# A change to a kernel

A Trainium2 kernel in raw Bass. Each change is traced through the code before it is run; then its result is given, and at the end why.

## The inputs

From the reference program:

~~~python
kernel_name = 'mk_metaformer_d1_conv_nchw1024_r4_504821'
~~~

The reference program's inputs, by name, type and shape:

~~~text
x: float32 [8, 256, 16, 16]
L0_conv_w1: float32 [8, 8]
L0_conv_b1: float32 [8]
L0_conv_gn_gamma: float32 [8]
L0_conv_gn_beta: float32 [8]
L0_conv_w_dw: float32 [8, 1, 3, 3]
L0_conv_b_dw: float32 [8]
L0_conv_w_pw: float32 [8, 8]
L0_conv_b_pw: float32 [8]
L0_conv_w_fp: float32 [8, 8]
L0_conv_b_fp: float32 [8]
L0_ffn_Wg: float32 [256, 8]
L0_ffn_W1: float32 [8, 256, 1024]
L0_ffn_b1: float32 [8, 1024]
L0_ffn_W2: float32 [8, 1024, 256]
L0_ffn_b2: float32 [8, 256]
~~~

## The kernel

This version passes the check below. Parts that the changes do not touch are left out, as marked.

~~~python
from contextlib import ExitStack
import numpy as np
import concourse.bass as bass
from concourse import mybir
ALU = mybir.AluOpType
ACT = mybir.ActivationFunctionType
AX_X = mybir.AxisListType.X
F32 = mybir.dt.float32
F16 = mybir.dt.float16
I32 = mybir.dt.int32
U32 = mybir.dt.uint32
P = 128
B, C, H, W = 8, 256, 16, 16
PX = H * W
NTOK = B * PX
NBLK = NTOK // P
CG = 8
HALVES = C // P
NT = B * HALVES
PAD = H + 2
KW = W // 2 + 1
NF = H * KW
NMIX = 2 * NF + H + W
TAPS = 3
E, F, TOP_K = 8, 1024, 2
DC, FC = C // P, F // P
SLOTS_MOST = NTOK * TOP_K
TILES = SLOTS_MOST // P + E - 1
TCOL = TILES + 1
TROWS = NTOK + P
EPS_C, EPS_G = 1e-6, 1e-5
XS, WS, HS, GS = 64.0, 256.0, 16.0, 16384.0
LOW = -3e38
PIECE = DC * F
EXPERT = 4 * PIECE
EARLY = 4
NSTG = 2
POOL_SPLITS = (0, 2, 4, 6, 8, 12)
DVE_SPLITS = tuple(n for n in range(2 * E) if n not in POOL_SPLITS)
UNROLL = 4
LEAD = 3
PEELED = 4
ROUNDS = (TILES - PEELED - 1) // UNROLL
TINY = 1e-30
def _columns(widths):
    at, out = 0, {}
    for name, n in widths:
        out[name] = slice(at, at + n)
        at += n
    return out, at
CONST, NCONST = _columns([("ident", P), ("blocks", P), ("resize", H), ("own", CG),
# ... lines 52 to 54 left out
PAR, NPAR = _columns([("w1", CG), ("wpw", CG), ("wdw", 9), ("b1", 1), ("gamma", 1), ("beta", 1),
                      ("bdw", 1), ("bpw", 1), ("bfp", 1), ("betarow", CG), ("wfp", CG * CG),
                      ("bpwrow", P), ("wg", HALVES * E), ("b1e", E * FC)])
def build(nc, x_tok, x_chan, const, const16, params, w1, w2, b2, out):
    with ExitStack() as ctx:
        def sb(name, shape, dt=F32):
            return ctx.enter_context(nc.sbuf_tensor(name, shape, dt))
        def sem(name):
            return ctx.enter_context(nc.semaphore(name))
        xn_rows = nc.dram_tensor("xn_rows", [TROWS, 2 * C], F16, kind="Internal").ap()
        wt = sb("wt", [P, E * EXPERT + NSTG * 2 * PIECE], F16)
        late = wt[:, EARLY * EXPERT:].bitcast(F32)
        stg = late[:, 2 * (E - EARLY) * PIECE:].rearrange("p (s n) -> p s n", n=PIECE)
        xln_tok = late[:, 0:NBLK * C].rearrange("p (k c) -> p k c", c=C)
        x_cm = late[:, 0:NT * PX].rearrange("p (t n) -> p t n", n=PX)
# ... lines 70 to 88 left out
        def view(at, n, dt=F32):
            v = fb[:, at:at + n]
            return v if dt is F32 else v.bitcast(dt)
# ... lines 92 to 113 left out
        eps_c, eps_g = eps[:, 0:1], eps[:, 1:2]
# ... lines 115 to 120 left out
        wgc = sb("wgc", [P, HALVES, E])
# ... lines 122 to 137 left out
        tmv = sb("tmv", [P, NBLK, 2])
        trs = sb("trs", [P, NBLK])
# ... lines 140 to 146 left out
        slot = sb("slot", [P, NBLK, E])
# ... lines 148 to 159 left out
        ps = ctx.enter_context(nc.psum_tensor("ps", [P, 8, 512], F32))
        QB, WB = [6, 7], [0, 1]
        xT_ps = ps[:, 0, 0:256].bitcast(F16)
        def h_ps(s):
            return ps[:, 1 + 2 * s:3 + 2 * s, :].rearrange("p b n -> p (b n)")
        def y_ps(s):
            return ps[:, 5 + s, :]
        const_in = sem("const_in")
        x_in = [sem(f"x_in{i}") for i in range(4)]
        stg_in = [sem(f"stg_in{i}") for i in range(NSTG)]
        raw_in = [sem(f"raw_in{i}") for i in range(2 * (E - EARLY))]
        b2_in = sem("b2_in")
        b2_step = sem("b2_step")
        xcm_in = sem("xcm_in")
        spare_set = sem("spare_set")
        t_out = sem("t_out")
        xn_out = [sem(f"xn_out{i}") for i in range(2)]
        hi_done = sem("hi_done")
        scaled_done = sem("scaled_done")
        pool_lo = sem("pool_lo")
        dve_lo = sem("dve_lo")
        dve_step = sem("dve_step")
        pad_zero = sem("pad_zero")
# ... lines 183 to 188 left out
        var_t = sem("var_t")
        dev_t = sem("dev_t")
# ... lines 191 to 196 left out
        fm_done = sem("fm_done")
# ... lines 198 to 212 left out
        z_done = sem("z_done")
        zt_done = sem("zt_done")
        t_done = sem("t_done")
        xn_done = sem("xn_done")
        xhi_done = sem("xhi_done")
        xlo_done = sem("xlo_done")
        logit_mm = sem("logit_mm")
# ... lines 220 to 226 left out
        b2_done = sem("b2_done")
# ... lines 228 to 242 left out
        def wpiece(n, part):
            at = (n // 2) * EXPERT
            if n % 2 == 0:
                return wt[:, at + part * PIECE:at + (part + 1) * PIECE]
            return wt[:, at + 2 * PIECE:at + EXPERT].rearrange("p (f v d) -> p f v d", f=FC, v=2)[:, :, part, :]
        def raw(n):
            k = n - 2 * EARLY
            return stg[:, n % NSTG, :] if k < 0 else late[:, (k + NSTG) * PIECE:(k + NSTG + 1) * PIECE]
        def wait_lo(engine, n):
            if n in POOL_SPLITS:
                engine.wait_ge(pool_lo, POOL_SPLITS.index(n) + 1)
            else:
                engine.wait_ge(dve_lo, DVE_SPLITS.index(n) + 1)
        def slot_of(u):
            return u if u < 4 else u % 2
        def staged(n):
            return raw(n) if n % 2 == 0 else raw(n).rearrange("p (f d) -> p f d", f=FC)
        w1_dram = w1.rearrange("e (c p) f -> e p c f", p=P)
        w2_dram = w2.rearrange("e (c p) d -> e p c d", p=P)
        out_rows = out[0:NTOK, :].rearrange("(k p) c -> p k c", p=P)
# ... lines 263 to 267 left out
        def moe(engine, step):
            for n in range(PEELED):
                step(0, n)
            with engine.Fori(0, ROUNDS) as j:
                for n in range(PEELED, PEELED + UNROLL):
                    step(j, n)
            for n in range(PEELED + UNROLL * ROUNDS, TILES):
                step(0, n)
        block = ctx.enter_context(nc.Block())
        @block.sync
        def _(sp):
            sp.dma_start(x_t := xt[:, 0:4, :], x_dram[:, 0:4, :]).then_inc(x_in[0], 16)
            sp.dma_start(par[:, :], params).then_inc(const_in, 16)
            sp.dma_start(cst[:, :], const).then_inc(const_in, 16)
            sp.dma_start(c16[:, :], const16).then_inc(const_in, 16)
            for q in range(1, 4):
                sp.dma_start(xt[:, 4 * q:4 * q + 4, :], x_dram[:, 4 * q:4 * q + 4, :]).then_inc(x_in[q], 16)
            for row in (0, 32):
                sp.dma_start(b2f[row:row + 1, :], b2).then_inc(b2_in, 16)
            sp.wait_ge(b2_zero, 2)
            sp.dma_start(xn_rows[NTOK:TROWS, :], zrow).then_inc(spare_set, 16)
            sp.dma_start(out[NTOK:TROWS, :], zrow.bitcast(F32)).then_inc(spare_set, 16)
            def load(n, arrived):
                src = (w1_dram if n % 2 == 0 else w2_dram)[n // 2]
                dst = raw(n).rearrange("p (c f) -> p c f", c=DC if n % 2 == 0 else FC)
                sp.dma_start(dst, src).then_inc(arrived, 16)
            def free(n):
                sp.wait_ge(hi_done, n + 1)
                wait_lo(sp, n)
            def load_after(n):
                free(n - NSTG)
                load(n, stg_in[n % NSTG])
            for n in range(NSTG):
                load(n, stg_in[n])
            load_after(2)
            sp.wait_ge(dft_done, NT)
            sp.wait_ge(tr_done, B)
            sp.dma_start(x_cm, x_chan.rearrange("b (a p) n -> p (b a) n", p=P)).then_inc(xcm_in, 16)
            load_after(3)
            load_after(4)
            def rows_out(b):
                sp.wait_ge(xhi_done, 2 * b + 2)
                sp.wait_ge(xlo_done, 2 * b + 2)
                sp.dma_start(xn_dram[:, 2 * b:2 * b + 2, :], xrow[:, b % 2]).then_inc(xn_out[b % 2], 16)
            for b in range(B):
                sp.wait_ge(t_done, b + 1)
                sp.dma_start(out_rows[:, 2 * b:2 * b + 2, :], xt[:, 2 * b:2 * b + 2, :]).then_inc(t_out, 16)
                if b < 3:
                    load_after(5 + b)
                elif b < 7:
                    rows_out(b - 3)
            sp.wait_ge(logit_mm, 1)
            for n in range(2 * EARLY, 2 * E):
                if n >= 2 * E - NSTG:
                    free(n - 2 * (E - EARLY))
                load(n, raw_in[n - 2 * EARLY])
            for b in range(4, B):
                rows_out(b)
        @block.gpsimd
        def _(pool):
            nc.gpsimd.memset(late[:, NBLK * C:NBLK * C + NT * PAD * PAD], 0.0).then_inc(pad_zero, 1)
            nc.gpsimd.memset(b2c[:, :], 0.0).then_inc(b2_zero, 1)
            nc.gpsimd.memset(zrow, 0.0).then_inc(b2_zero, 1)
            nc.gpsimd.memset(fb[:, 1824:2848], 0.0)
            nc.gpsimd.memset(fb[:, 0:1024], 0.0).then_inc(pad_zero, 1)
            g = nc.gpsimd
            pool.wait_ge(pad_zero, 2)
            pool.wait_ge(b2_step, 2)
            g.tensor_tensor(out=b2c[32:33, :], in0=b2f[32:33, :], in1=b2hi[32:33, :], op=ALU.subtract)\
                .then_inc(b2_done, 1)
            def split_lo(n):
                if n == 0:
                    pool.wait_ge(b2_done, 1)
                pool.wait_ge(scaled_done, POOL_SPLITS.index(n) + 1)
                g.tensor_tensor(out=wpiece(n, 1), in0=staged(n), in1=wpiece(n, 0), op=ALU.subtract)\
                    .then_inc(pool_lo, 1)
            def rows_lo(b):
                for k in (2 * b, 2 * b + 1):
                    pool.wait_ge(xhi_done, k + 1)
                    g.tensor_tensor(out=xrow[:, b % 2, k % 2, C:2 * C], in0=xn[:, k % 2, :],
                                    in1=xrow[:, b % 2, k % 2, 0:C], op=ALU.subtract).then_inc(xlo_done, 1)
            split_lo(0)
            for t in range(NT):
                pool.wait_ge(gate_sig, t // CG + 1)
                if t == 0:
                    pool.wait_ge(tr_copied, B)
                g.tensor_tensor(
                    out=gated[:, t].rearrange("p (h w) -> p h w", w=W), in0=xln_pad[:, t, 1:1 + H, 1:1 + W],
                    in1=sg[:, t, 0:H].unsqueeze(2).broadcast_to([P, H, W]), op=ALU.mult).then_inc(gate_row, 1)
            for u in range(NT // 2):
                if u == 0:
                    pool.wait_ge(fm_done, 1)
                if u >= 2:
                    pool.wait_ge(map_done, u - 1)
                for s in range(2):
                    t = 2 * u + s
                    g.tensor_tensor(
                        out=rf[:, u % 2, s * PX:(s + 1) * PX].rearrange("p (i j) -> p i j", j=W),
                        in0=cc("resize").unsqueeze(2).broadcast_to([P, H, W]),
                        in1=fm[:, t, :].unsqueeze(1).broadcast_to([P, H, W]), op=ALU.mult).then_inc(rf_done, 1)
                if u in (1, 3):
                    split_lo({1: 2, 3: 4}[u])
                if u >= 6:
                    rows_lo(u - 6)
            rows_lo(2)
            split_lo(6)
            for b in range(3, 6):
                rows_lo(b)
            split_lo(8)
            rows_lo(6)
            rows_lo(7)
            split_lo(12)
            pool.wait_ge(table_done, 1)
            pool.wait_ge(spare_set, 32)
            pool.wait_ge(t_out, 16 * B)
            for s in range(2):
                pool.wait_ge(xn_out[s], 16 * (B // 2))
            def gather(j, n):
                i, g = UNROLL * j + n, n % UNROLL
                if n >= UNROLL:
                    pool.wait_ge(xT_mm, i - (UNROLL - 1))
                copied, count = (gather_index, i - (UNROLL - 1)) if n >= UNROLL else (first_index, n + 1)
                nc.gpsimd.tensor_copy(idxc[:, g:g + 1], idx[:, bass.ds(i, 1)]).then_inc(copied, 1)
                pool.wait_ge(table_done, 1)
                pool.wait_ge(copied, count)
                nc.gpsimd.indirect_dma_start(
                    out=xg[:, g, :], out_offset=None, in_=xn_rows,
                    in_offset=bass.IndirectOffsetOnAxis(ap=idxc[:, g:g + 1].bitcast(U32), axis=0),
                ).then_inc(g_in[g], 16)
# ... lines 397 to 409 left out
            def step(j, n):
                if n >= LEAD:
                    add(j, n - LEAD)
                if not isinstance(j, int) or n + LEAD < TILES:
                    gather(j, n + LEAD)
# ... lines 415 to 417 left out
            for n in range(TILES - LEAD, TILES):
                add(0, n)
            pool.wait_ge(add_out, 16 * TILES)
        @block.scalar
        def _(act):
            pieces = [0]
            def split_hi():
                n = pieces[0]
                pieces[0] += 1
                if n < 2 * EARLY:
                    act.wait_ge(stg_in[n % NSTG], 16 * (n // NSTG + 1))
                else:
                    act.wait_ge(raw_in[n - 2 * EARLY], 16)
                k = n - 2 * EARLY
                if k >= NSTG:
                    wait_lo(act, n - NSTG)
                elif k >= 0:
                    act.wait_ge(logit_mm, 1)
                    act.wait_ge(zt_done, B)
                nc.scalar.activation(wpiece(n, 0), staged(n), ACT.Copy, scale=WS).then_inc(hi_done, 1)
                if n in POOL_SPLITS:
                    act.wait_ge(hi_done, n + 1)
                    nc.scalar.activation(raw(n), raw(n), ACT.Copy, scale=WS).then_inc(scaled_done, 1)
            def deviation(dst, var, eps, done):
                nc.scalar.activation(dst, var, ACT.Sqrt, bias=eps[:, 0:1]).then_inc(done, 1)
            act.wait_ge(eps_set, 1)
            for b in range(2):
# ... lines 445 to 449 left out
            for b in range(B):
# ... lines 451 to 462 left out
                if b == 1:
                    act.wait_ge(b2_in, 32)
                    act.wait_ge(b2_zero, 2)
                    nc.scalar.activation(b2c[0:1, :], b2f[0:1, :], ACT.Copy, scale=WS)
                    nc.scalar.activation(b2hi[32:33, :], b2f[32:33, :], ACT.Copy, scale=WS).then_inc(b2_step, 1)
                    act.wait_ge(b2_step, 1)
                    nc.scalar.activation(b2f[32:33, :], b2f[32:33, :], ACT.Copy, scale=WS).then_inc(b2_step, 1)
                if b in (3, 4):
                    split_hi()
            def shift(u):
                act.wait_ge(taps_mm, u + 1)
                if u >= 4:
                    act.wait_ge(map_done, u - 3 if u < 6 else u - 1)
                for r in range(TAPS):
                    q = slice(32 * r, 32 * r + 32)
                    src, dst, n = max(r - 1, 0), max(1 - r, 0), H - abs(r - 1)
                    a = nc.scalar.activation(
                        shifted[slot_of(u)][q, :].rearrange("p (t h w) -> p t h w", t=2, w=W)[:, :, dst:dst + n, :],
                        ps[q, QB[u % 2], :].rearrange("p (t h w) -> p t h w", t=2, w=W)[:, :, src:src + n, :],
                        ACT.Copy)
                a.then_inc(shift_done, 1)
            act.wait_ge(gate_mm, 1)
            for g in range(2):
                n = NT // 2
                nc.scalar.activation(sg[:, g * n:(g + 1) * n, :],
                                     ps[:, 4, g * 256:(g + 1) * 256].rearrange("p (t n) -> p t n", t=n),
                                     ACT.Sigmoid, bias=col("b1"), scale=1.0 / H).then_inc(gate_sig, 1)
            shift(0)
            act.wait_ge(exp_in, 2)
            nc.scalar.activation(s2r[:, 1, :], s2r[:, 0, :], ACT.Exp).then_inc(exp_done, 1)
            shift(1)
            act.wait_ge(mag_done, NT)
            nc.scalar.activation(mag, mag, ACT.Sqrt).then_inc(root_done, 1)
            shift(2)
            shift(3)
# ... lines 498 to 500 left out
            def sigmoids(u):
                act.wait_ge(map_done, u + 1)
                for t in (2 * u, 2 * u + 1):
                    if t == 0:
                        act.wait_ge(coef_done, 5)
                    if t >= 2:
                        act.wait_ge(z_done, t - 1)
                    nc.scalar.activation(sig[:, t % 2, :], ps[:, WB[u % 2], (t % 2) * PX:(t % 2 + 1) * PX],
                                         ACT.Sigmoid, bias=bias[:, t:t + 1]).then_inc(sig_done, 1)
            def rows_hi(b):
                for k in (2 * b, 2 * b + 1):
                    act.wait_ge(xn_done, k + 1)
                    if k % 2 == 0 and b >= 2:
                        act.wait_ge(xn_out[b % 2], 16 * (b // 2))
                    nc.scalar.activation(xrow[:, b % 2, k % 2, 0:C], xn[:, k % 2, :], ACT.Copy).then_inc(xhi_done, 1)
            def deviations(u):
                act.wait_ge(var_t, u - 1)
                for n in (u - 3, u - 2):
                    deviation(trs[:, 2 * n:2 * n + 2], tmv[:, 2 * n:2 * n + 2, 1], eps_g, dev_t)
            for u in range(B):
                sigmoids(u)
                if u in (0, 1, 4, 5):
                    shift(u + 4 if u < 2 else u + 2)
                if u in (3, 5, 7):
                    deviations(u)
                if u >= 4:
                    rows_hi(u - 4)
                if u in (1, 2, 3, 5, 6):
                    split_hi()
            deviations(B + 1)
            rows_hi(4)
            act.wait_ge(logit_done, 1)
            nc.scalar.activation(sgl[:, :, :], lg[:, :, :], ACT.Sigmoid).then_inc(sigl_done, 1)
            rows_hi(5)
            split_hi()
            split_hi()
            rows_hi(6)
            rows_hi(7)
            for _ in range(2 * (E - EARLY) - 2):
                split_hi()
            act.wait_ge(table_done, 1)
            def step(j, n):
                i, s = UNROLL * j + n, n % 2
                e = act.value_load(texp[0:1, bass.ds(i, 1)], min_val=0, max_val=E - 1)
                act.wait_ge(l1_mm, i + 1)
                if n >= 2:
                    act.wait_ge(h_done, i - 1)
                for f in range(FC):
                    a = nc.scalar.activation(hid[:, s, f * P:(f + 1) * P], h_ps(s)[:, f * P:(f + 1) * P],
                                             ACT.Gelu_apprx_tanh,
                                             bias=par[:, bass.ds(e * FC + (PAR["b1e"].start + f), 1)],
                                             scale=1.0 / (XS * WS))
                a.then_inc(gelu_done, 1)
            moe(act, step)
        @block.tensor
        def _(pe):
# ... lines 557 to 587 left out
            def taps(u):
                if u >= 2:
                    pe.wait_ge(shift_done, u - 1)
                for k in range(TAPS):
                    m = pe.matmul(ps[0:96, QB[u % 2], :], tapw[:, k, :],
                                  xln_pad[:, 2 * u:2 * u + 2, 1:1 + H, k:k + W],
                                  start=(k == 0), stop=(k == TAPS - 1))
                m.then_inc(taps_mm, 1)
# ... lines 596 to 618 left out
            pe.wait_ge(gate_sig, 2)
            for k in range(NBLK):
                for a in range(HALVES):
                    pe.matmul(ps[:, 4, k * E:(k + 1) * E], x_cm[:, k // 2 * 2 + a, k % 2 * P:(k % 2 + 1) * P],
                              wgc[:, a, :], start=(k == 0 and a == 0), stop=False, skip_group_check=True)
            taps(4)
            pe.wait_ge(small_ready, 5)
            pe.matmul(ps[:, 5, 288:288 + NT], cc("blocks"), bterm[:, :], start=True, stop=True).then_inc(small_mm, 1)
            taps(5)
            def back(b):
# ... lines 629 to 675 left out
            def turn(j, n):
                g = n % UNROLL
                pe.wait_ge(g_in[g], 16 * (j + n // UNROLL) + 16)
                for c in range(4):
                    m = pe.transpose(xT_ps[:, c * P:(c + 1) * P], xg[:, g, c * P:(c + 1) * P], ident16)
                m.then_inc(xT_mm, 1)
            expert = [pe.alloc_register(f"expert{n}") for n in range(UNROLL)]
            def load_expert(j, n):
                pe.reg_load(expert[n % UNROLL], texp[0:1, bass.ds(UNROLL * j + n, 1)])
            def step(j, n):
                i, s = UNROLL * j + n, n % 2
                one, two = n < TILES, n >= 2
                if one:
                    e1 = pe.snap(expert[n % UNROLL], min_val=0, max_val=E - 1)
                if two:
                    e2 = pe.snap(expert[(n - 2) % UNROLL], min_val=0, max_val=E - 1)
                if n < 2:
                    pe.wait_ge(xT_done, i + 1)
                else:
                    pe.wait_ge(h_done, i - 1)
                for f in range(FC):
                    for c in range(DC if one else 0):
                        dst = h_ps(s)[:, f * P:(f + 1) * P]
                        hi = wt[:, bass.ds(e1 * EXPERT + (c * F + f * P), P)]
                        lo = wt[:, bass.ds(e1 * EXPERT + (PIECE + c * F + f * P), P)]
                        pe.matmul(dst, hi, xT[:, s, c * P:(c + 1) * P], start=(c == 0 and f % 4 == 0), stop=False,
                                  skip_group_check=True)
                        pe.matmul(dst, hi, xT[:, s, (2 + c) * P:(3 + c) * P], start=False, stop=False,
                                  skip_group_check=True)
                        m = pe.matmul(dst, lo, xT[:, s, c * P:(c + 1) * P], start=False, stop=(c == DC - 1),
                                      skip_group_check=True)
                        if (f, c) == (FC - 1, DC - 1):
                            m.then_inc(l1_mm, 1)
                    if two:
                        w = wt[:, bass.ds(e2 * EXPERT + (2 * PIECE + f * 2 * C), 2 * C)]
                        hi = wt[:, bass.ds(e2 * EXPERT + (2 * PIECE + f * 2 * C), C)]
                        pe.matmul(y_ps(s), hhi[:, s, f * P:(f + 1) * P], w, start=(f == 0), stop=False)
                        pe.matmul(y_ps(s)[:, 0:C], hlo[:, s, f * P:(f + 1) * P], hi, start=False, stop=False)
                    if f == 1 and (not isinstance(j, int) or n + 1 < TILES):
                        turn(j, n + 1)
                    if f == FC // 2 and (not isinstance(j, int) or n + 1 < TILES):
                        load_expert(j, n + 1)
                if two:
                    pe.matmul(y_ps(s)[:, 0:C], c16[:, C16["bias"]], b2c[:, bass.ds(e2 * C, C)],
                              start=False, stop=True).then_inc(l2_mm, 1)
# ... lines 721 to 726 left out
        def _(dve):
            v = nc.vector
            steps = [0]
            def link(ins):
                steps[0] += 1
                ins.then_inc(dve_step, 1)
                dve.wait_ge(dve_step, steps[0])
            def split_lo(n):
                dve.wait_ge(hi_done, n + 1)
                v.scalar_tensor_tensor(out=wpiece(n, 1), in0=staged(n), scalar=WS, in1=wpiece(n, 0),
                                       op0=ALU.mult, op1=ALU.subtract).then_inc(dve_lo, 1)
            def diag(dst, row):
                return v.tensor_tensor(out=dst.rearrange("p (g c) -> p g c", c=CG),
                                       in0=cc("blocks").rearrange("p (g c) -> p g c", c=CG),
                                       in1=row.unsqueeze(1).broadcast_to([P, P // CG, CG]), op=ALU.mult)
# ... lines 742 to 745 left out
            def stats_c(b):
                if b % 2 == 0:
                    dve.wait_ge(x_in[b // 2], 16)
                for k in (2 * b, 2 * b + 1):
                    ins = v.bn_stats(bn6[:, k, :], xt[:, k, :])
                link(ins)
                for k in (2 * b, 2 * b + 1):
                    ins = v.bn_aggr(mv[:, k, :], bn6[:, k, :])
                ins.then_inc(var_c, 1)
            def norm_c(b):
                dve.wait_ge(dev_c, b + 1)
                link(v.reciprocal(rstd[:, 2 * b:2 * b + 2], rstd[:, 2 * b:2 * b + 2]))
                for k in (2 * b, 2 * b + 1):
                    ins = v.tensor_scalar(xln_tok[:, k, :], xt[:, k, :], mv[:, k, 0:1], rstd[:, k:k + 1],
                                          ALU.subtract, ALU.mult)
                ins.then_inc(ln_done, 1)
            def power(t):
                dve.wait_ge(sq_done, t + 1)
                if t == 0:
                    dve.wait_ge(spare_set, 32)
                v.scalar_tensor_tensor(out=mag[:, t, :], in0=sq[:, t % 2, 0:NF], scalar=TINY, in1=sq[:, t % 2, NF:2 * NF],
                                       op0=ALU.max, op1=ALU.add).then_inc(mag_done, 1)
# ... lines 768 to 809 left out
                norm_c(b)
                power(2 * (b - 2))
                power(2 * (b - 2) + 1)
            for b in (B - 2, B - 1):
                power(2 * b)
                power(2 * b + 1)
            dve.wait_ge(tr_copied, B)
            link(v.tensor_reduce(out=tot[:, :], in_=rc[:, :, 0:H], axis=AX_X, op=ALU.add))
            v.tensor_copy(r3[:, :, 1:2], tot[:, :].unsqueeze(2))
            v.tensor_tensor(out=r3[:, :, 0:1], in0=tot[:, :].unsqueeze(2), in1=rc[:, :, H - 1:H], op=ALU.subtract)
# ... lines 820 to 834 left out
            def gate(t):
                dve.wait_ge(gate_row, t + 1)
                gv = gated[:, t].rearrange("p (h w) -> p h w", w=W)
                v.tensor_tensor(out=gv, in0=gv, in1=sg[:, t, H:H + W].unsqueeze(1).broadcast_to([P, H, W]),
                                op=ALU.mult).then_inc(gated_done, 1)
# ... lines 840 to 873 left out
            def weigh(t):
                if t >= 4:
                    dve.wait_ge(map_done, t // 2 - 1)
                v.tensor_scalar(coefw[:, t % 4, :], cc("blocks"), coef[:, t:t + 1], None, ALU.mult).then_inc(coef_done, 1)
            dve.wait_ge(dve_step, steps[0])
            for t in range(4):
                weigh(t)
            dve.wait_ge(small_mm, 4)
            v.tensor_scalar(bias[:, :], ps[:, 5, 288:288 + NT], col("bfp"), None, ALU.add).then_inc(coef_done, 1)
            split_lo(1)
            def apply_gate(t):
                dve.wait_ge(sig_done, t + 1)
                v.tensor_tensor(out=z[:, t, :].rearrange("p (h w) -> p h w", w=W), in0=inner(t, 1)[:, 0],
                                in1=sig[:, t % 2, :].rearrange("p (h w) -> p h w", w=W), op=ALU.mult).then_inc(z_done, 1)
            def add_x(b):
                dve.wait_ge(zt_done, b + 1)
                v.tensor_tensor(out=xt[:, 2 * b:2 * b + 2, :], in0=ps[:, 2 + b % 2, :].rearrange("p (k c) -> p k c", c=C),
                                in1=xt[:, 2 * b:2 * b + 2, :], op=ALU.add).then_inc(t_done, 1)
            def stats_t(b):
                dve.wait_ge(t_done, b + 1)
                for k in (2 * b, 2 * b + 1):
                    ins = v.bn_stats(bn6[:, k, :], xt[:, k, :])
                link(ins)
                for k in (2 * b, 2 * b + 1):
                    ins = v.bn_aggr(tmv[:, k, :], bn6[:, k, :])
                ins.then_inc(var_t, 1)
            def invert(b, n):
                dve.wait_ge(dev_t, b + n)
                at = slice(2 * b, 2 * (b + n))
                link(v.reciprocal(trs[:, at], trs[:, at]))
                link(v.tensor_scalar(trs64[:, at], trs[:, at], XS, None, ALU.mult))
            def norm_t(b):
                for k in (2 * b, 2 * b + 1):
                    if k >= 2:
                        dve.wait_ge(xlo_done, k - 1)
                        dve.wait_ge(xhi_done, k - 1)
                    v.tensor_scalar(xn[:, k % 2, :], xt[:, k, :], tmv[:, k, 0:1], trs64[:, k:k + 1],
                                    ALU.subtract, ALU.mult).then_inc(xn_done, 1)
            for b in range(B + 2):
# ... lines 913 to 918 left out
                if b >= 2:
                    add_x(b - 2)
                    stats_t(b - 2)
                if 4 <= b < B:
                    invert(b - 4, 1)
                    norm_t(b - 4)
                if b in (2, 4, 7):
                    split_lo({2: 3, 4: 5, 7: 7}[b])
            invert(4, 2)
            norm_t(4)
            invert(6, 2)
            dve.wait_ge(logit_mm, 1)
            link(v.tensor_tensor(out=lg[:, :, :], in0=ps[:, 4, 0:NBLK * E].rearrange("p (k e) -> p k e", e=E),
                                 in1=trs[:, :].unsqueeze(2).broadcast_to([P, NBLK, E]), op=ALU.mult))
# ... lines 933 to 944 left out
                                           op0=ALU.mult, op1=ALU.add).then_inc(logit_done, 1)
                    dve.wait_ge(logit_done, 1)
            v.tensor_tensor(out=sel16[:, :, :], in0=pick[:, 0], in1=pick[:, 1], op=ALU.add).then_inc(sel_done, 1)
            norm_t(5)
            dve.wait_ge(prefix_mm, 1)
            link(v.tensor_copy(cnt[:, :], ps[:, 5, NBLK * E:(NBLK + 1) * E]))
            over = view(2176, E * NBLK).rearrange("p (e k) -> p e k", k=NBLK)
# ... lines 952 to 955 left out
            link(v.tensor_tensor(out=low, in0=cc("before").rearrange("p (e j) -> p e j", j=E),
                                 in1=tcnt[:, 0, :].unsqueeze(1).broadcast_to([P, E, E]), op=ALU.mult))
# ... lines 958 to 976 left out
            link(v.tensor_scalar(place16[:, 2], psum_pick[:, :, 1, :], GS, None, ALU.mult))
            link(v.scalar_tensor_tensor(out=place16[:, 3], in0=psum_pick[:, :, 1, :], scalar=GS, in1=place16[:, 2],
                                        op0=ALU.mult, op1=ALU.subtract))
            dve.wait_ge(t_out, 16 * B)
            flat = lambda n: place16[:, n].rearrange("p a k -> p (a k)")
            by_tile = lambda x: x.unsqueeze(2).broadcast_to([P, 2 * NBLK, TCOL])
            v.tensor_tensor(out=hot, in0=c16[:, C16["iota"]].unsqueeze(1).broadcast_to([P, 2 * NBLK, P]),
                            in1=flat(0).unsqueeze(2).broadcast_to([P, 2 * NBLK, P]), op=ALU.is_equal)
# ... lines 985 to 988 left out
                ins = v.tensor_tensor(out=pay[:, half, 1, :], in0=pay[:, half, 0, :],
                                      in1=tok16[:, :].unsqueeze(2).broadcast_to([P, NBLK, TCOL]), op=ALU.mult)
            ins.then_inc(hot_done, 1)
            norm_t(6)
            link(v.tensor_tensor(out=texpf[:, :, :], in0=cc("tiles").unsqueeze(2).broadcast_to([P, TCOL, E]),
                                 in1=tcnt[:, 2, :].unsqueeze(1).broadcast_to([P, TCOL, E]), op=ALU.is_ge))
            link(v.tensor_reduce(out=texpc[:, :], in_=texpf[:, :, :], axis=AX_X, op=ALU.add))
            v.tensor_scalar(texp[:, :], texpc[:, :], float(E - 1), None, ALU.min)
            norm_t(7)
            dve.wait_ge(table_mm, 1)
            link(v.tensor_scalar(found[:, :], ps[:, 7, TCOL:2 * TCOL], cc("spare"), None, ALU.add))
            v.scalar_tensor_tensor(out=idx[:, :], in0=ps[:, 7, 0:TCOL], scalar=cc("minusrow"), in1=found[:, :],
                                   op0=ALU.mult, op1=ALU.add).then_inc(table_done, 1)
            for n in (2, 3):
                ins = v.tensor_tensor(out=pay[:, :, n, :], in0=pay[:, :, 0, :], in1=by_tile(flat(n)), op=ALU.mult)
            ins.then_inc(hot_done, 1)
            for n in DVE_SPLITS[EARLY:]:
                split_lo(n)
            dve.wait_ge(table_mm, 2)
            unscale = 1.0 / (GS * WS * HS)
            link(v.tensor_scalar(gates[:, :], ps[:, 6, 0:TCOL], unscale, None, ALU.mult))
            link(v.scalar_tensor_tensor(out=gates[:, :], in0=ps[:, 6, TCOL:2 * TCOL], scalar=unscale, in1=gates[:, :],
                                        op0=ALU.mult, op1=ALU.add))
            def rows_T(j, n):
                i, s = UNROLL * j + n, n % 2
                dve.wait_ge(xT_mm, i + 1)
                if n >= 2:
                    dve.wait_ge(l1_mm, i - 1)
                v.tensor_copy(xT[:, s, :], xT_ps).then_inc(xT_done, 1)
            def halves(j, n):
                i, s = UNROLL * j + n, n % 2
                dve.wait_ge(gelu_done, i + 1)
                if n >= 2:
                    dve.wait_ge(l2_mm, i - 1)
                v.tensor_scalar(hhi[:, s, :], hid[:, s, :], HS, None, ALU.mult).then_inc(hhi_done, 1)
                dve.wait_ge(hhi_done, i + 1)
                v.scalar_tensor_tensor(out=hlo[:, s, :], in0=hid[:, s, :], scalar=HS, in1=hhi[:, s, :],
                                       op0=ALU.mult, op1=ALU.subtract).then_inc(h_done, 1)
            def scaled(j, n):
                i, s = UNROLL * j + n, n % 2
                gate = gates[:, bass.ds(i, 1)]
                dve.wait_ge(l2_mm, i + 1)
                if n >= 2:
                    dve.wait_ge(add_out, 16 * i - 16)
                v.tensor_scalar(yb[:, s, :], y_ps(s)[:, C:2 * C], gate, None, ALU.mult).then_inc(ylo_done, 1)
                dve.wait_ge(ylo_done, i + 1)
                v.scalar_tensor_tensor(out=yb[:, s, :], in0=y_ps(s)[:, 0:C], scalar=gate, in1=yb[:, s, :],
                                       op0=ALU.mult, op1=ALU.add).then_inc(y_done, 1)
            def step(j, n):
                if not isinstance(j, int) or n + 1 < TILES:
                    rows_T(j, n + 1)
                if n >= 1:
                    halves(j, n - 1)
                if n >= 2:
                    scaled(j, n - 2)
# ... lines 1044 to 1086 left out
def kernel(**inputs):
# ... lines 1088 to 1094 left out
    par[:, PAR["w1"]] = np.tile(g["w1"].T, (n, 1))
    par[:, PAR["wpw"]] = np.tile(g["w_pw"].T, (n, 1))
    par[:, PAR["wdw"]] = np.tile(g["w_dw"].reshape(CG, 9), (n, 1))
    for name, key in (("b1", "b1"), ("gamma", "gn_gamma"), ("beta", "gn_beta"), ("bdw", "b_dw"), ("bpw", "b_pw"), ("bfp", "b_fp")):
        par[:, PAR[name]] = np.tile(g[key][:, None], (n, 1))
    par[:, PAR["betarow"]] = g["gn_beta"][None, :]
    par[:, PAR["wfp"]] = g["w_fp"].reshape(1, -1)
    par[:, PAR["bpwrow"]] = np.tile(g["b_pw"], n)[None, :]
# ... lines 1103 to 1114 left out
    aps = [nc.dram_tensor(k, v.shape, mybir.dt.from_np(v.dtype), kind="ExternalInput").ap() for k, v in arrays.items()]
    out = nc.dram_tensor("out", (TROWS, C), F32, kind="ExternalOutput").ap()
# ... lines 1117 to 1121 left out
~~~

## The check

Each version is built for the chip and then run in the instruction-level simulator with its race detector on. The run must end, and the outputs must be finite and agree with the reference within bounds. A version can fail by a data race, a semaphore race, a deadlock, NaN or inf, wrong values, a read of memory that it has not written, or a refusal by the build. The simulator fills memory that was never written with NaN and refuses most reads of bytes that still belong to an earlier tile.

## Change 1, to the kernel above

~~~diff
--- before.py
+++ after.py
@@ -35,8 +35,9 @@
 EXPERT = 4 * PIECE
 EARLY = 4
 NSTG = 2
-POOL_SPLITS = (0, 2, 4, 6, 8, 12)
-DVE_SPLITS = tuple(n for n in range(2 * E) if n not in POOL_SPLITS)
+ORDER = (1, 0, 3, 2, 5, 7, 4, 6, 8, 9, 15, 10, 11, 12, 13, 14)
+POOL_SPLITS = (0, 2, 4, 8, 10, 12)
+DVE_SPLITS = tuple(n for n in ORDER if n not in POOL_SPLITS)
 UNROLL = 4
 LEAD = 3
 PEELED = 4
@@ -167,7 +168,6 @@
         const_in = sem("const_in")
         x_in = [sem(f"x_in{i}") for i in range(4)]
         stg_in = [sem(f"stg_in{i}") for i in range(NSTG)]
-        raw_in = [sem(f"raw_in{i}") for i in range(2 * (E - EARLY))]
         b2_in = sem("b2_in")
         b2_step = sem("b2_step")
         xcm_in = sem("xcm_in")
@@ -176,6 +176,7 @@
         xn_out = [sem(f"xn_out{i}") for i in range(2)]
         hi_done = sem("hi_done")
         scaled_done = sem("scaled_done")
+        x_logit_mm = sem("x_logit_mm")
         pool_lo = sem("pool_lo")
         dve_lo = sem("dve_lo")
         dve_step = sem("dve_step")
@@ -245,18 +246,17 @@
             if n % 2 == 0:
                 return wt[:, at + part * PIECE:at + (part + 1) * PIECE]
             return wt[:, at + 2 * PIECE:at + EXPERT].rearrange("p (f v d) -> p f v d", f=FC, v=2)[:, :, part, :]
-        def raw(n):
-            k = n - 2 * EARLY
-            return stg[:, n % NSTG, :] if k < 0 else late[:, (k + NSTG) * PIECE:(k + NSTG + 1) * PIECE]
+        def splits(n):
+            return (POOL_SPLITS, 0) if n in POOL_SPLITS else (DVE_SPLITS, 1)
+        def wait_hi(engine, n):
+            engine.wait_ge(hi_done, ORDER.index(n) + 1)
         def wait_lo(engine, n):
-            if n in POOL_SPLITS:
-                engine.wait_ge(pool_lo, POOL_SPLITS.index(n) + 1)
-            else:
-                engine.wait_ge(dve_lo, DVE_SPLITS.index(n) + 1)
+            engine.wait_ge(pool_lo if n in POOL_SPLITS else dve_lo, splits(n)[0].index(n) + 1)
         def slot_of(u):
             return u if u < 4 else u % 2
         def staged(n):
-            return raw(n) if n % 2 == 0 else raw(n).rearrange("p (f d) -> p f d", f=FC)
+            piece = stg[:, splits(n)[1], :]
+            return piece if n % 2 == 0 else piece.rearrange("p (f d) -> p f d", f=FC)
         w1_dram = w1.rearrange("e (c p) f -> e p c f", p=P)
         w2_dram = w2.rearrange("e (c p) d -> e p c d", p=P)
         out_rows = out[0:NTOK, :].rearrange("(k p) c -> p k c", p=P)
@@ -287,24 +287,20 @@
             sp.wait_ge(b2_zero, 2)
             sp.dma_start(xn_rows[NTOK:TROWS, :], zrow).then_inc(spare_set, 16)
             sp.dma_start(out[NTOK:TROWS, :], zrow.bitcast(F32)).then_inc(spare_set, 16)
-            def load(n, arrived):
+            def load(n):
+                shared, slot = splits(n)
+                if n != shared[0]:
+                    wait_lo(sp, shared[shared.index(n) - 1])
                 src = (w1_dram if n % 2 == 0 else w2_dram)[n // 2]
-                dst = raw(n).rearrange("p (c f) -> p c f", c=DC if n % 2 == 0 else FC)
-                sp.dma_start(dst, src).then_inc(arrived, 16)
-            def free(n):
-                sp.wait_ge(hi_done, n + 1)
-                wait_lo(sp, n)
-            def load_after(n):
-                free(n - NSTG)
-                load(n, stg_in[n % NSTG])
-            for n in range(NSTG):
-                load(n, stg_in[n])
-            load_after(2)
+                dst = stg[:, slot, :].rearrange("p (c f) -> p c f", c=DC if n % 2 == 0 else FC)
+                sp.dma_start(dst, src).then_inc(stg_in[slot], 16)
+            for n in ORDER[0:6]:
+                load(n)
             sp.wait_ge(dft_done, NT)
             sp.wait_ge(tr_done, B)
             sp.dma_start(x_cm, x_chan.rearrange("b (a p) n -> p (b a) n", p=P)).then_inc(xcm_in, 16)
-            load_after(3)
-            load_after(4)
+            for n in ORDER[6:10]:
+                load(n)
             def rows_out(b):
                 sp.wait_ge(xhi_done, 2 * b + 2)
                 sp.wait_ge(xlo_done, 2 * b + 2)
@@ -312,17 +308,12 @@
             for b in range(B):
                 sp.wait_ge(t_done, b + 1)
                 sp.dma_start(out_rows[:, 2 * b:2 * b + 2, :], xt[:, 2 * b:2 * b + 2, :]).then_inc(t_out, 16)
-                if b < 3:
-                    load_after(5 + b)
-                elif b < 7:
-                    rows_out(b - 3)
-            sp.wait_ge(logit_mm, 1)
-            for n in range(2 * EARLY, 2 * E):
-                if n >= 2 * E - NSTG:
-                    free(n - 2 * (E - EARLY))
-                load(n, raw_in[n - 2 * EARLY])
-            for b in range(4, B):
+                if b in (1, 2, 3):
+                    load({1: 15, 2: 10, 3: 11}[b])
+            for b in range(B):
                 rows_out(b)
+                if b in (0, 1, 6):
+                    load({0: 12, 1: 13, 6: 14}[b])
         @block.gpsimd
         def _(pool):
             nc.gpsimd.memset(late[:, NBLK * C:NBLK * C + NT * PAD * PAD], 0.0).then_inc(pad_zero, 1)
@@ -335,9 +326,10 @@
             pool.wait_ge(b2_step, 2)
             g.tensor_tensor(out=b2c[32:33, :], in0=b2f[32:33, :], in1=b2hi[32:33, :], op=ALU.subtract)\
                 .then_inc(b2_done, 1)
+            def scale(n):
+                wait_hi(pool, n)
+                g.tensor_scalar(staged(n), staged(n), WS, None, ALU.mult).then_inc(scaled_done, 1)
             def split_lo(n):
-                if n == 0:
-                    pool.wait_ge(b2_done, 1)
                 pool.wait_ge(scaled_done, POOL_SPLITS.index(n) + 1)
                 g.tensor_tensor(out=wpiece(n, 1), in0=staged(n), in1=wpiece(n, 0), op=ALU.subtract)\
                     .then_inc(pool_lo, 1)
@@ -346,7 +338,10 @@
                     pool.wait_ge(xhi_done, k + 1)
                     g.tensor_tensor(out=xrow[:, b % 2, k % 2, C:2 * C], in0=xn[:, k % 2, :],
                                     in1=xrow[:, b % 2, k % 2, 0:C], op=ALU.subtract).then_inc(xlo_done, 1)
-            split_lo(0)
+            pool.wait_ge(b2_done, 1)
+            for n in (0, 2):
+                scale(n)
+                split_lo(n)
             for t in range(NT):
                 pool.wait_ge(gate_sig, t // CG + 1)
                 if t == 0:
@@ -354,6 +349,8 @@
                 g.tensor_tensor(
                     out=gated[:, t].rearrange("p (h w) -> p h w", w=W), in0=xln_pad[:, t, 1:1 + H, 1:1 + W],
                     in1=sg[:, t, 0:H].unsqueeze(2).broadcast_to([P, H, W]), op=ALU.mult).then_inc(gate_row, 1)
+            scale(4)
+            split_lo(4)
             for u in range(NT // 2):
                 if u == 0:
                     pool.wait_ge(fm_done, 1)
@@ -365,18 +362,19 @@
                         out=rf[:, u % 2, s * PX:(s + 1) * PX].rearrange("p (i j) -> p i j", j=W),
                         in0=cc("resize").unsqueeze(2).broadcast_to([P, H, W]),
                         in1=fm[:, t, :].unsqueeze(1).broadcast_to([P, H, W]), op=ALU.mult).then_inc(rf_done, 1)
-                if u in (1, 3):
-                    split_lo({1: 2, 3: 4}[u])
-                if u >= 6:
-                    rows_lo(u - 6)
-            rows_lo(2)
-            split_lo(6)
-            for b in range(3, 6):
+                if u == 3:
+                    scale(8)
+                if u == 4:
+                    split_lo(8)
+            scale(10)
+            split_lo(10)
+            for b in range(3):
                 rows_lo(b)
-            split_lo(8)
-            rows_lo(6)
-            rows_lo(7)
+            scale(12)
+            rows_lo(3)
             split_lo(12)
+            for b in range(4, B):
+                rows_lo(b)
             pool.wait_ge(table_done, 1)
             pool.wait_ge(spare_set, 32)
             pool.wait_ge(t_out, 16 * B)
@@ -422,22 +420,19 @@
         def _(act):
             pieces = [0]
             def split_hi():
-                n = pieces[0]
+                n = ORDER[pieces[0]]
                 pieces[0] += 1
-                if n < 2 * EARLY:
-                    act.wait_ge(stg_in[n % NSTG], 16 * (n // NSTG + 1))
-                else:
-                    act.wait_ge(raw_in[n - 2 * EARLY], 16)
-                k = n - 2 * EARLY
-                if k >= NSTG:
-                    wait_lo(act, n - NSTG)
-                elif k >= 0:
+                shared, slot = splits(n)
+                act.wait_ge(stg_in[slot], 16 * (shared.index(n) + 1))
+                if n in (8, 9):
+                    act.wait_ge(x_logit_mm, 1)
+                elif n == 15:
+                    act.wait_ge(fm_done, 1)
+                elif n in (10, 11, 12):
+                    act.wait_ge(z_done, {10: 7, 11: 13, 12: 16}[n])
+                elif n in (13, 14):
                     act.wait_ge(logit_mm, 1)
-                    act.wait_ge(zt_done, B)
                 nc.scalar.activation(wpiece(n, 0), staged(n), ACT.Copy, scale=WS).then_inc(hi_done, 1)
-                if n in POOL_SPLITS:
-                    act.wait_ge(hi_done, n + 1)
-                    nc.scalar.activation(raw(n), raw(n), ACT.Copy, scale=WS).then_inc(scaled_done, 1)
             def deviation(dst, var, eps, done):
                 nc.scalar.activation(dst, var, ACT.Sqrt, bias=eps[:, 0:1]).then_inc(done, 1)
             act.wait_ge(eps_set, 1)
@@ -467,7 +462,7 @@
                     nc.scalar.activation(b2hi[32:33, :], b2f[32:33, :], ACT.Copy, scale=WS).then_inc(b2_step, 1)
                     act.wait_ge(b2_step, 1)
                     nc.scalar.activation(b2f[32:33, :], b2f[32:33, :], ACT.Copy, scale=WS).then_inc(b2_step, 1)
-                if b in (3, 4):
+                if b in (1, 2, 3, 5, 6):
                     split_hi()
             def shift(u):
                 act.wait_ge(taps_mm, u + 1)
@@ -491,6 +486,7 @@
             act.wait_ge(exp_in, 2)
             nc.scalar.activation(s2r[:, 1, :], s2r[:, 0, :], ACT.Exp).then_inc(exp_done, 1)
             shift(1)
+            split_hi()
             act.wait_ge(mag_done, NT)
             nc.scalar.activation(mag, mag, ACT.Sqrt).then_inc(root_done, 1)
             shift(2)
@@ -513,31 +509,29 @@
                     if k % 2 == 0 and b >= 2:
                         act.wait_ge(xn_out[b % 2], 16 * (b // 2))
                     nc.scalar.activation(xrow[:, b % 2, k % 2, 0:C], xn[:, k % 2, :], ACT.Copy).then_inc(xhi_done, 1)
-            def deviations(u):
-                act.wait_ge(var_t, u - 1)
-                for n in (u - 3, u - 2):
-                    deviation(trs[:, 2 * n:2 * n + 2], tmv[:, 2 * n:2 * n + 2, 1], eps_g, dev_t)
+            def deviations(b):
+                act.wait_ge(var_t, b + 4)
+                deviation(trs[:, 2 * b:2 * b + 8], tmv[:, 2 * b:2 * b + 8, 1], eps_g, dev_t)
             for u in range(B):
                 sigmoids(u)
                 if u in (0, 1, 4, 5):
                     shift(u + 4 if u < 2 else u + 2)
-                if u in (3, 5, 7):
-                    deviations(u)
-                if u >= 4:
-                    rows_hi(u - 4)
-                if u in (1, 2, 3, 5, 6):
+                if u in (0, 1, 2, 4, 6):
                     split_hi()
-            deviations(B + 1)
-            rows_hi(4)
+            deviations(0)
+            rows_hi(0)
+            deviations(4)
+            rows_hi(1)
             act.wait_ge(logit_done, 1)
             nc.scalar.activation(sgl[:, :, :], lg[:, :, :], ACT.Sigmoid).then_inc(sigl_done, 1)
-            rows_hi(5)
             split_hi()
+            rows_hi(2)
             split_hi()
-            rows_hi(6)
-            rows_hi(7)
-            for _ in range(2 * (E - EARLY) - 2):
-                split_hi()
+            rows_hi(3)
+            split_hi()
+            for b in range(4, B):
+                rows_hi(b)
+            split_hi()
             act.wait_ge(table_done, 1)
             def step(j, n):
                 i, s = UNROLL * j + n, n % 2
@@ -619,8 +613,9 @@
             pe.wait_ge(gate_sig, 2)
             for k in range(NBLK):
                 for a in range(HALVES):
-                    pe.matmul(ps[:, 4, k * E:(k + 1) * E], x_cm[:, k // 2 * 2 + a, k % 2 * P:(k % 2 + 1) * P],
-                              wgc[:, a, :], start=(k == 0 and a == 0), stop=False, skip_group_check=True)
+                    m = pe.matmul(ps[:, 4, k * E:(k + 1) * E], x_cm[:, k // 2 * 2 + a, k % 2 * P:(k % 2 + 1) * P],
+                                  wgc[:, a, :], start=(k == 0 and a == 0), stop=False, skip_group_check=True)
+            m.then_inc(x_logit_mm, 1)
             taps(4)
             pe.wait_ge(small_ready, 5)
             pe.matmul(ps[:, 5, 288:288 + NT], cc("blocks"), bterm[:, :], start=True, stop=True).then_inc(small_mm, 1)
@@ -732,7 +727,7 @@
                 ins.then_inc(dve_step, 1)
                 dve.wait_ge(dve_step, steps[0])
             def split_lo(n):
-                dve.wait_ge(hi_done, n + 1)
+                wait_hi(dve, n)
                 v.scalar_tensor_tensor(out=wpiece(n, 1), in0=staged(n), scalar=WS, in1=wpiece(n, 0),
                                        op0=ALU.mult, op1=ALU.subtract).then_inc(dve_lo, 1)
             def diag(dst, row):
@@ -810,9 +805,13 @@
                 norm_c(b)
                 power(2 * (b - 2))
                 power(2 * (b - 2) + 1)
+                if b in (3, 6):
+                    split_lo({3: 1, 6: 3}[b])
             for b in (B - 2, B - 1):
                 power(2 * b)
                 power(2 * b + 1)
+                if b == B - 2:
+                    split_lo(5)
             dve.wait_ge(tr_copied, B)
             link(v.tensor_reduce(out=tot[:, :], in_=rc[:, :, 0:H], axis=AX_X, op=ALU.add))
             v.tensor_copy(r3[:, :, 1:2], tot[:, :].unsqueeze(2))
@@ -880,7 +879,7 @@
                 weigh(t)
             dve.wait_ge(small_mm, 4)
             v.tensor_scalar(bias[:, :], ps[:, 5, 288:288 + NT], col("bfp"), None, ALU.add).then_inc(coef_done, 1)
-            split_lo(1)
+            split_lo(7)
             def apply_gate(t):
                 dve.wait_ge(sig_done, t + 1)
                 v.tensor_tensor(out=z[:, t, :].rearrange("p (h w) -> p h w", w=W), in0=inner(t, 1)[:, 0],
@@ -897,9 +896,9 @@
                 for k in (2 * b, 2 * b + 1):
                     ins = v.bn_aggr(tmv[:, k, :], bn6[:, k, :])
                 ins.then_inc(var_t, 1)
-            def invert(b, n):
-                dve.wait_ge(dev_t, b + n)
-                at = slice(2 * b, 2 * (b + n))
+            def invert(b):
+                dve.wait_ge(dev_t, b // 4 + 1)
+                at = slice(2 * b, 2 * b + 8)
                 link(v.reciprocal(trs[:, at], trs[:, at]))
                 link(v.tensor_scalar(trs64[:, at], trs[:, at], XS, None, ALU.mult))
             def norm_t(b):
@@ -919,14 +918,13 @@
                 if b >= 2:
                     add_x(b - 2)
                     stats_t(b - 2)
-                if 4 <= b < B:
-                    invert(b - 4, 1)
-                    norm_t(b - 4)
-                if b in (2, 4, 7):
-                    split_lo({2: 3, 4: 5, 7: 7}[b])
-            invert(4, 2)
-            norm_t(4)
-            invert(6, 2)
+                if b in (0, 3, 5):
+                    split_lo({0: 6, 3: 9, 5: 15}[b])
+                if b == B:
+                    invert(0)
+                    norm_t(0)
+            norm_t(1)
+            invert(4)
             dve.wait_ge(logit_mm, 1)
             link(v.tensor_tensor(out=lg[:, :, :], in0=ps[:, 4, 0:NBLK * E].rearrange("p (k e) -> p k e", e=E),
                                  in1=trs[:, :].unsqueeze(2).broadcast_to([P, NBLK, E]), op=ALU.mult))
@@ -945,7 +943,7 @@
                                            op0=ALU.mult, op1=ALU.add).then_inc(logit_done, 1)
                     dve.wait_ge(logit_done, 1)
             v.tensor_tensor(out=sel16[:, :, :], in0=pick[:, 0], in1=pick[:, 1], op=ALU.add).then_inc(sel_done, 1)
-            norm_t(5)
+            norm_t(2)
             dve.wait_ge(prefix_mm, 1)
             link(v.tensor_copy(cnt[:, :], ps[:, 5, NBLK * E:(NBLK + 1) * E]))
             over = view(2176, E * NBLK).rearrange("p (e k) -> p e k", k=NBLK)
@@ -977,7 +975,9 @@
             link(v.tensor_scalar(place16[:, 2], psum_pick[:, :, 1, :], GS, None, ALU.mult))
             link(v.scalar_tensor_tensor(out=place16[:, 3], in0=psum_pick[:, :, 1, :], scalar=GS, in1=place16[:, 2],
                                         op0=ALU.mult, op1=ALU.subtract))
+            norm_t(3)
             dve.wait_ge(t_out, 16 * B)
+            dve.wait_ge(xn_done, 8)
             flat = lambda n: place16[:, n].rearrange("p a k -> p (a k)")
             by_tile = lambda x: x.unsqueeze(2).broadcast_to([P, 2 * NBLK, TCOL])
             v.tensor_tensor(out=hot, in0=c16[:, C16["iota"]].unsqueeze(1).broadcast_to([P, 2 * NBLK, P]),
@@ -989,21 +989,24 @@
                 ins = v.tensor_tensor(out=pay[:, half, 1, :], in0=pay[:, half, 0, :],
                                       in1=tok16[:, :].unsqueeze(2).broadcast_to([P, NBLK, TCOL]), op=ALU.mult)
             ins.then_inc(hot_done, 1)
-            norm_t(6)
+            split_lo(11)
+            norm_t(4)
             link(v.tensor_tensor(out=texpf[:, :, :], in0=cc("tiles").unsqueeze(2).broadcast_to([P, TCOL, E]),
                                  in1=tcnt[:, 2, :].unsqueeze(1).broadcast_to([P, TCOL, E]), op=ALU.is_ge))
             link(v.tensor_reduce(out=texpc[:, :], in_=texpf[:, :, :], axis=AX_X, op=ALU.add))
             v.tensor_scalar(texp[:, :], texpc[:, :], float(E - 1), None, ALU.min)
-            norm_t(7)
+            norm_t(5)
             dve.wait_ge(table_mm, 1)
             link(v.tensor_scalar(found[:, :], ps[:, 7, TCOL:2 * TCOL], cc("spare"), None, ALU.add))
             v.scalar_tensor_tensor(out=idx[:, :], in0=ps[:, 7, 0:TCOL], scalar=cc("minusrow"), in1=found[:, :],
                                    op0=ALU.mult, op1=ALU.add).then_inc(table_done, 1)
+            norm_t(6)
+            split_lo(13)
+            norm_t(7)
             for n in (2, 3):
                 ins = v.tensor_tensor(out=pay[:, :, n, :], in0=pay[:, :, 0, :], in1=by_tile(flat(n)), op=ALU.mult)
             ins.then_inc(hot_done, 1)
-            for n in DVE_SPLITS[EARLY:]:
-                split_lo(n)
+            split_lo(14)
             dve.wait_ge(table_mm, 2)
             unscale = 1.0 / (GS * WS * HS)
             link(v.tensor_scalar(gates[:, :], ps[:, 6, 0:TCOL], unscale, None, ALU.mult))
~~~

### Trace

1. Hunks in order.
   - Constants: `ORDER` added, `POOL_SPLITS` becomes (0,2,4,8,10,12), `DVE_SPLITS` follows `ORDER`.
   - Semaphores: `raw_in` removed, `x_logit_mm` added.
   - Helpers: `raw` goes; `staged(n)` is stg slot 0 for Pool pieces and slot 1 for DVE pieces; `wait_hi` and `wait_lo` use indices.
   - SP: all loads go through `stg`, `rows_out` moves after the t loop.
   - Pool: `scale(n)` replaces the ACT scaling, splits and `rows_lo` move.
   - ACT: `split_hi` follows `ORDER` with new waits; `deviations` covers 8 columns.
   - PE: last x-logit matmul increments `x_logit_mm`.
   - DVE: splits, `invert` and `norm_t` move; `xn_done` wait added before `hot`.

2. Index tables. `DVE_SPLITS` = 1,3,5,7,6,9,15,11,13,14 (ten, as before); `POOL_SPLITS` has six, as before. DVE code issues 1 (b=3), 3 (b=6), 5 (b=B-2), 7, 6 (b=0), 9 (b=3), 15 (b=5), 11, 13, 14. Pool issues 0,2,4,8,10,12. Both match their tables, so each `wait_lo` count names the right piece.

3. Does ACT issue 16 `split_hi`? Printed: 5 in the first loop, 1 after `shift(1)`, 5 in the u loop, 4 at the end, making 15. The passing code prints 2+5+2+6 = 15 as well and needs 16, so one call sits in unprinted, unchanged lines. If that call follows `shift(3)` (lines 498 to 500), the sequence is 1,0,3,2,5 | 7 | 4 | 6,8,9,15,10 | 11,12,13,14. This agrees with the special waits: 8 and 9 fall at u=1,2.

4. Staging reuse. `load(3)` waits `dve_lo` 1. That split waited `hi_done` 1, so both readers of slot 1 are finished. `load(2)` waits `pool_lo` 1, behind `scale(0)` and hi 0. Each slot has one DMA in flight, so `stg_in[slot]` at 16*(index+1) is the full count of that load; the Trainium skill's DMA page warns about two DMAs sharing a semaphore, which does not occur here. Last trip: 14 waits `dve_lo` 9, and ACT waits `stg_in[1]` at 160. Closed.

5. Pool scaling. `scale(n)` does `wait_hi(pool, n)` and then writes `staged(n)` in place; `split_lo` waits `scaled_done` index+1. SBUF fp32 operands are within GpSimd's reach and PSUM is untouched. `wait_ge(scaled_done, ...)` orders the read after the write. Closed.

6. Deadlock in the first part. ACT b=3 (hi 3) needs load 3, which needs split_lo(1) at DVE b=3. That needs `power(3)`, i.e. `sq_done` 4, and `dev_c` 4. The producers are partly unprinted; at two squares per b they belong to ACT b≤1. ACT b=6 (hi 5) needs split_lo(3) at DVE b=6, with `power(9)`, `sq_done` 10, from ACT b=4. Split 5 waits `hi_done` 5, from ACT b=6, after `power(13)`. Load 7 and then `x_cm` follow. No cycle appears.

7. Middle part. Pool `scale(4)` waits `hi_done` 7 before any rf. Does ACT need rf before hi 4? The shifts 0 to 3 wait only `taps_mm`, since `map_done` enters at `u >= 4`. Load 4 needs `pool_lo` 2, whose hi 2 is ACT b=5. Load 6 needs split_lo(7), after bias. Load 9 needs split_lo(6) at DVE b=0, which needs `hi_done` 8 from ACT u=0. Load 15 needs `t_done` 2 (DVE b=3) and `dve_lo` 6 (same b). ACT u=4 takes it, needing gates only through t=7, and DVE b=5 splits it. Load 10 needs `pool_lo` 4, split at Pool u=4 after hi 8 at ACT u=1. Closed.

8. Tail. Load 11 needs `dve_lo` 7. `rows_out(0)` comes first, then load 12 on `pool_lo` 5, `rows_out(1)`, then load 13 on `dve_lo` 8. Split_lo(11) waits `hi_done` 13, and it sits after `norm_t(3)`, which needs `xlo_done` 6 from `rows_lo(2)`, ahead of `scale(12)`. `rows_hi(4)` needs `xn_out[0]` 32 from `rows_out(2)`, after load 13. `norm_t(4)` needs `xlo_done` 7 from `rows_lo(3)`, behind `scale(12)`, `hi_done` 14. Load 14 follows `rows_out(6)`; `rows_hi(7)` needs `rows_out(5)`. Everything moves.

9. Overwriting `late`. In F32 columns: piece 8 is 0:2048, 9 is 2048:4096, 10 is 4096:6144, 11 is 6144:8192, 12 is 8192:10240, 15 is 14336:16384. Pieces 8 and 9 overwrite `x_cm`; the last reader increments `x_logit_mm`, and PE matmuls complete in order. The pad starts at 4096 with 324 per t. Piece 10 reaches offset 2048, inside t=6, and `z_done` 7 covers t 0..6. Piece 11 reaches 4096, inside t=12, and 13 covers it. Taps of t≤7 were awaited by shifts 0 to 3. Pieces 11 to 14 are also behind `logit_done`, hence behind `logit_mm` and `zt_done` 8 through DVE. Piece 15 waits `fm_done`; the tenants of 14336:16384 are in lines left out.

10. Could hi 3 collide with b2 scratch? Load 3 no longer follows `pool_lo` 1. The homes of `b2f` and `b2hi` are left out, so nothing printed shows an overlap. Pool still waits `b2_done` before piece 0.

11. Statistics. `deviations(0)` waits `var_t` 4 and fills `trs` 0:8; `deviations(4)` waits 8 and fills 8:16. `invert(0)` waits `dev_t` 1 and `invert(4)` waits 2, both before `lg`. ACT's write to 8:16 and DVE's inversion of 0:8 are disjoint.

12. Does `hot` destroy `xt` rows still needed? `norm_t(4)` and `norm_t(5)` now follow `hot`. `hot` is 32*128 two-byte values, 2048 F32 columns, i.e. xt blocks 0..7 if it aliases the start of xt. `wait_ge(xn_done, 8)` covers exactly those blocks. `pay` takes 32*4*40 two-byte values, 2560 columns. Beside `hot` that cannot have fitted in xt blocks 0..11, the only ones free in the passing code. Its home is unprinted, but the numbers agree with the added wait.

13. Weighing. All counts and orders traced close. The riskiest new access is ACT's early write of piece 10 over `xln_pad`, closed by `act.wait_ge(z_done, {10: 7, ...}[n])`. What remains is unseen aliasing for pieces 15 and 3 and around `hot`. The forecast is a pass.

Verdict before the run: it passes the check (chance of passing: 75 in 100).

### Result

The version passed the check.

## Why change 1 passed

A near version deadlocked:

~~~text
DeadlockException: Deadlock detected!
simulate(): machine quiescent with 46 timeline(s) still parked — deadlock:
  core 0 I-124: parked on SemWait { wait: SyncWait { sync_type: semaphore, id: 118, ant_name: Some("dve_lo"), wait_mode: sem_ge_imm, wait_value: Some(9), wait_reg: None }, receive_overhead_ns: 0 }
  core 0 I-1938: parked on SemWait { wait: SyncWait { sync_type: semaphore, id: 162, ant_name: Some("hot_done"), wait_mode: sem_ge_imm, wait_value: Some(2), wait_reg: None }, receive_overhead_ns: 29 }
~~~

From that version to this one:

~~~diff
--- before.py
+++ after.py
@@ -313,6 +313,6 @@
             for b in range(B):
                 rows_out(b)
-                if b in (0, 1, 3):
-                    load({0: 12, 1: 13, 3: 14}[b])
+                if b in (0, 1, 6):
+                    load({0: 12, 1: 13, 6: 14}[b])
         @block.gpsimd
         def _(pool):
@@ -1002,10 +1002,10 @@
                                    op0=ALU.mult, op1=ALU.add).then_inc(table_done, 1)
             norm_t(6)
+            split_lo(13)
             norm_t(7)
             for n in (2, 3):
                 ins = v.tensor_tensor(out=pay[:, :, n, :], in0=pay[:, :, 0, :], in1=by_tile(flat(n)), op=ALU.mult)
             ins.then_inc(hot_done, 1)
-            for n in (13, 14):
-                split_lo(n)
+            split_lo(14)
             dve.wait_ge(table_mm, 2)
             unscale = 1.0 / (GS * WS * HS)
~~~

The easiest place to break is the ring between SP's last load and the row traffic. `load` for piece 14 waits `dve_lo` 9, which is the split of piece 13. In the near version SP reached that wait after `rows_out(3)`, while DVE split 13 only after `norm_t(7)`.

`norm_t(7)` first waits `xlo_done` 13, from `rows_lo(6)`, which needs `rows_hi(6)`. That waits `xn_out[0]` at 48, and the third increment comes from `rows_out(4)`, behind the blocked load. The message shows I-124 parked on `dve_lo` 9. I-1938, parked on `hot_done` 2, is likely PE waiting for the second payload, since that increment also follows `norm_t(7)`.

Here `load({0: 12, 1: 13, 6: 14}[b])` lets `rows_out(4)` to `rows_out(6)` go first. `split_lo(13)` stands before `norm_t(7)`, after `norm_t(6)`, whose `xlo_done` 12 needs rows no later than `rows_out(3)`. By the code either edit alone opens the ring (not run).

The deciding rule comes from the code: a queue parked on a wait issues nothing behind it, so no wait may depend on its own later work.

On a chip. No chip run of this version is shown, and a pass in the simulator leaves that open.

The trace in hindsight. The forecast was right. Step 8 is the step nearest the decision. It places load 14 after `rows_out(6)` and traces the `xn_out` and `xlo_done` counts. It closes with "Everything moves" without following `norm_t(7)` to `rows_out(4)` or naming the place of `split_lo(13)`, so the real risk is only partly closed. Step 13 ranks piece 10 over `xln_pad` as riskiest instead.

Step 3 (the sixteenth `split_hi`), step 6 (square counts), step 9 (tenants under piece 15), step 10 (b2 buffers) and step 12 (home of `hot`) rest on left-out lines. The pass settles those doubts for the simulator only.

To carry over. When loads, row stores and splits are reordered across queues that share staging slots and a two-deep row buffer, follow each queue's last waits around the ring and check that none needs work placed behind it on the same queue.
